# A change to a kernel

A Trainium2 kernel in raw Bass. Each change is traced through the code before it is run; then its result is given, and at the end why.

## The inputs

From the reference program:

~~~python
kernel_name = 'mk_early_fusion_d2_tok_img768_r4_f1f5f2'
~~~

The reference program's inputs, by name, type and shape:

~~~text
x: float32 [16, 3, 96, 96]
txt: float32 [16, 512, 192]
L0_tok_ln_w: float32 [3, 96, 96]
L0_tok_ln_b: float32 [3, 96, 96]
L0_tok_conv_w: float32 [3, 3, 1, 1]
L0_tok_conv_b: float32 [3]
L0_tok_proj_w: float32 [192, 768]
L0_tok_proj_b: float32 [192]
L0_tok_pos_emb: float32 [1, 36, 192]
L0_attn_W_qkv: float32 [192, 576]
L0_attn_W_proj: float32 [192, 192]
L0_attn_b_proj: float32 [192]
L0_attn_proj_mat: float32 [44, 16]
L0_ffn_Wqk: float32 [192, 384]
L0_ffn_bqk: float32 [384]
L0_ffn_Wv: float32 [3, 192, 64]
L0_ffn_bv: float32 [3, 64]
L0_ffn_conv_w: float32 [64, 1, 3]
L0_ffn_conv_b: float32 [64]
L0_ffn_glob: float32 [4, 64]
L0_ffn_pos_bias: float32 [64, 64]
L0_ffn_Wg1: float32 [192, 32]
L0_ffn_bg1: float32 [32]
L0_ffn_Wg2: float32 [32, 3]
L0_ffn_bg2: float32 [3]
L0_ffn_Wp: float32 [192, 192]
L0_ffn_bp: float32 [192]
L1_attn_wq: float32 [192, 192]
L1_attn_bq: float32 [192]
L1_attn_wk: float32 [192, 192]
L1_attn_bk: float32 [192]
L1_attn_wv: float32 [192, 192]
L1_attn_bv: float32 [192]
L1_attn_wo: float32 [192, 192]
L1_attn_bo: float32 [192]
L1_attn_th1_w: float32 [12, 12]
L1_attn_th1_b: float32 [12]
L1_attn_th2_w: float32 [12, 12]
L1_attn_th2_b: float32 [12]
L1_ffn_Ws: float32 [192, 9]
L1_ffn_bs: float32 [9]
L1_ffn_W1: float32 [9, 192, 768]
L1_ffn_b1: float32 [9, 768]
L1_ffn_W2: float32 [9, 768, 192]
L1_ffn_b2: float32 [9, 192]
~~~

## The kernel

This version passes the check below. Parts that the changes do not touch are left out, as marked.

~~~python
from contextlib import ExitStack
import concourse.bass as bass
from concourse import mybir
from concourse.alu_op_type import AluOpType as ALU
ACT = mybir.ActivationFunctionType
AX = mybir.AxisListType
F32, I32, U32 = mybir.dt.float32, mybir.dt.int32, mybir.dt.uint32
B = 16
IMG, PATCH, CH = 96, 16, 3
SIDE = IMG // PATCH
NPATCH = SIDE * SIDE
PIX = CH * PATCH * PATCH
NTXT = 512
N = NPATCH + NTXT
R = 110
T = 5
NP = R * T
LAST = N - R * (T - 1)
D = 192
C = 96
KC = D // C
# ... lines 22 to 28 stand in the diff
E1 = 9
FF = 768
# ... lines 31 to 44 left out
PC = 64
NC = D // PC
# ... lines 47 to 56 left out
        self.sem, self.per, self.first = nc.alloc_semaphore(name), per, int(primed)
# ... lines 58 to 66 left out
        self.sem, self.first = nc.alloc_semaphore(name), first
# ... lines 68 to 71 left out
class Chain:
    def __init__(self, eng, marks, turn):
        self.eng, self.marks, self.turn, self.n = eng, marks, turn, 0
    def __call__(self, ins):
        self.n += 1
        ins.then_inc(self.marks.sem, 1)
        self.eng.wait_ge(self.marks.sem, self.marks.now(self.turn, self.n))
# ... lines 79 to 84 left out
def chunked(w):
    return w.rearrange("(c p) n -> p c n", c=KC)
def row(v):
    return v.rearrange("(a n) -> a n", a=1)
def setup(k, A):
    nc = k.nc
    k.wide = nc.alloc_sbuf_tensor("X", [128, B * T, D], F32)
    k.X = k.wide[0:R]
    k.ident = nc.alloc_sbuf_tensor("ident", [128, 128], F32)
# ... lines 94 to 96 left out
    k.PS = nc.alloc_psum_tensor("PS", [128, 8, 512], F32)
def early_weights(k, pf_ctx, ga_ctx):
    nc = k.nc
    def sb(ctx, name, shape):
        return ctx.enter_context(nc.sbuf_tensor("w_" + name, shape, F32, side="right"))
    k.pf, k.ga = Core(), Core()
    pf, ga = k.pf, k.ga
    ga.wqk = sb(ga_ctx, "ga_wqk", [C + 1, KC, 2 * D])
    ga.wv = sb(ga_ctx, "ga_wv", [C + 1, KC, D])
    ga.wg1 = sb(ga_ctx, "ga_wg1", [C + 1, KC, HID])
    ga.wg2 = sb(ga_ctx, "ga_wg2", [HID + 1, E0])
    ga.wpa = sb(ga_ctx, "ga_wpa", [2 * HD0, D])
# ... lines 109 to 116 stand in the diff
    pf.eps = sb(pf_ctx, "pf_eps", [128, 1])
def late_weights(k, ctx):
    nc = k.nc
    def sb(name, shape):
        return ctx.enter_context(nc.sbuf_tensor("w_" + name, shape, F32))
# ... lines 122 to 132 left out
def patch_tokens(k, A):
    nc, X, PS = k.nc, k.X, k.PS
    KP = PIX // 128
    G3 = 3
    W3 = G3 * NPATCH
    NG3 = -(-B // G3)
# ... lines 139 to 147 stand in the diff
        cw = sb("cw", [128, CH * CH])
# ... lines 149 to 157 left out
        xT = sb("xT", [128, 2, KP, W3])
# ... lines 159 to 161 left out
        sq = sb("sq", [W3, NG3])
# ... lines 163 to 166 left out
        def sem(name):
            return nc.alloc_semaphore("tk_" + name)
        proj_in, w_in, ln_in, text_in = sem("proj_in"), sem("w_in"), sem("ln_in"), sem("text_in")
        img_in = [sem(f"img_in{j}") for j in range(G3)]
        zeroed, empty, filled, made = sem("zeroed"), sem("empty"), sem("filled"), sem("made")
        step, offset, biased, posted = sem("step"), sem("offset"), sem("biased"), sem("posted")
# ... lines 173 to 181 stand in the diff
        NGA = 16 * (4 * 2 + 2 * E0 + 2 + 2 + 3 + 2)
        with nc.Block() as block:
# ... lines 184 to 194 left out
            def product(pe, g):
# ... lines 196 to 198 left out
                for q in range(KP):
                    ins = pe.matmul(PS[0:W3, 4 + g % 2, 0:D], xT[:, g % 2, q, :], weff[:, q, :], start=q == 0, stop=q == KP - 1)
# ... lines 201 to 213 stand in the diff
                    s = slice(j * NPATCH, (j + 1) * NPATCH)
                    sp.dma_start(posb[s], A["L0_tok_pos_emb"][0]).then_inc(w_in, 16)
                for j in range(G3):
# ... lines 217 to 225 stand in the diff
                sp.dma_start(X[NPATCH:R, 0::T, :], txt[0:R - NPATCH]).then_inc(text_in, 16)
# ... lines 227 to 230 left out
                for src, n, dst in ((0, 128, 0), (D, 128, 128), (128, 64, 256), (D + 128, 64, 320)):
                    sp.dma_start(ga.wqk[0:C, :, dst:dst + n], chunked(A["L0_ffn_Wqk"])[:, :, src:src + n]).then_inc(ga_in, 16)
                    sp.dma_start(ga.wqk[C:C + 1, KC - 1, dst:dst + n], row(A["L0_ffn_bqk"])[:, src:src + n]).then_inc(ga_in, 16)
                for e in range(E0):
                    sp.dma_start(ga.wv[0:C, :, e * HD0:(e + 1) * HD0], chunked(A["L0_ffn_Wv"][e])).then_inc(ga_in, 16)
                    sp.dma_start(ga.wv[C:C + 1, KC - 1, e * HD0:(e + 1) * HD0], row(A["L0_ffn_bv"][e])).then_inc(ga_in, 16)
                sp.dma_start(ga.wg1[0:C], chunked(A["L0_ffn_Wg1"])).then_inc(ga_in, 16)
                sp.dma_start(ga.wg1[C:C + 1, KC - 1, :], row(A["L0_ffn_bg1"])).then_inc(ga_in, 16)
                sp.dma_start(ga.wg2[0:HID], A["L0_ffn_Wg2"]).then_inc(ga_in, 16)
                sp.dma_start(ga.wg2[HID:HID + 1], row(A["L0_ffn_bg2"])).then_inc(ga_in, 16)
                sp.dma_start(ga.wpa[:], A["L0_ffn_Wp"][0:2 * HD0]).then_inc(ga_in, 16)
                sp.dma_start(ga.wpb[0:HD0], A["L0_ffn_Wp"][2 * HD0:D]).then_inc(ga_in, 16)
                sp.dma_start(ga.wpb[HD0:HD0 + 1], row(A["L0_ffn_bp"])).then_inc(ga_in, 16)
# ... lines 244 to 250 stand in the diff
                act.wait_ge(empty, 1)
                for j in range(G3):
# ... lines 253 to 270 stand in the diff
                        act.wait_ge(turned, g - 1)
                    act.activation(xn[:, g % 2, :], img[:, g, :], ACT.Identity, bias=shift[:, g:g + 1], scale=rstd[:, g:g + 1]) \
                       .then_inc(centred, 1)
                    if g:
                        take_turned(act, g - 1)
# ... lines 276 to 282 stand in the diff
                pool.memset(k.mhalf[:], -0.5)
# ... lines 284 to 287 left out
                pool.affine_select(out=mean_of[:], in_=mean_of[:], compare_op=ALU.is_ge, fill=0.0, base=NPATCH - 1,
                                   pattern=[[NPATCH, G3], [0, NPATCH]], channel_multiplier=-1).then_inc(made, 1)
                pool.affine_select(out=k.ident[:], in_=k.ident[:], compare_op=ALU.not_equal, fill=1.0,
                                   base=0, pattern=[[-1, 128]], channel_multiplier=1).then_inc(made, 1)
                pool.affine_select(out=k.causal[:], in_=k.causal[:], compare_op=ALU.is_ge, fill=NEG,
                                   base=0, pattern=[[-1, R]], channel_multiplier=1)
                pool.memset(own[:], 1.0).then_inc(owned, 1)
                pool.memset(pf.epsrow[:], 0.0).then_inc(owned, 1)
                pool.memset(pf.eps[:], 1e-4)
                pool.wait_ge(owned, 2)
                pool.affine_select(out=own[:, 0:1], in_=own[:, 0:1], compare_op=ALU.is_gt, fill=0.0, base=M,
                                   pattern=[[0, 1]], channel_multiplier=-1).then_inc(owned, 1)
                pool.affine_select(out=own[:, 1:2], in_=own[:, 1:2], compare_op=ALU.is_ge, fill=0.0, base=-M,
                                   pattern=[[0, 1]], channel_multiplier=1).then_inc(owned, 1)
# ... lines 302 to 309 left out
                pool.wait_ge(ga_in, NGA)
# ... lines 311 to 315 left out
            def _(dve):
# ... lines 317 to 352 left out
                dve.tensor_tensor(mv[:, :, 1], mv[:, :, 1], sq[:], ALU.add).then_inc(stats, 1)
# ... lines 354 to 362 left out
                for g in range(NG3):
# ... lines 364 to 366 left out
                    dve.tensor_tensor(xn[:, g % 2, :], xn[:, g % 2, :], lnb[:], ALU.add).then_inc(normed, 1)
# ... lines 368 to 394 stand in the diff
                ins.then_inc(biased, 1)
                pe.wait_ge(made, 2)
# ... lines 397 to 403 stand in the diff
                        pe.wait_ge(xT_in, g - 1)
                    bank = 2 * (g % 2)
                    for q in range(KP):
                        ins = pe.transpose(PS[:, bank + q // 3, q % 3 * W3:(q % 3 + 1) * W3], xn[:, g % 2, q * 128:(q + 1) * 128],
                                           k.ident[0:W3, 0:W3])
# ... lines 409 to 412 left out
class Norm:
# ... lines 414 to 416 left out
        def sb(n, shape):
            return ctx.enter_context(nc.sbuf_tensor(name + n, shape, F32))
# ... lines 419 to 423 left out
        self.xT = sb("xT", [C + 1, KC, NP])
# ... lines 425 to 451 left out
    def pe(self, pe, b):
        PS, ident = self.k.PS, self.k.ident
# ... lines 454 to 460 left out
    def act(self, act, b):
        PS, W = self.k.PS, (T - 1) * R
        for c in range(KC):
            act.wait_ge(self.turned.sem, self.turned.now(b, c + 1))
            act.activation(self.xT[0:C, c, 0:W], PS[0:C, c, 0:W], ACT.Copy).then_inc(self.xT_ready.sem, 1)
        act.wait_ge(self.turned.sem, self.turned.now(b, 3))
        act.activation(self.xT[0:C, :, W:NP], PS[0:C, 2, 0:KC * R].rearrange("p (c n) -> p c n", c=KC), ACT.Copy) \
           .then_inc(self.xT_ready.sem, 1)
def kin(c):
    return C + 1 if c == KC - 1 else C
# ... lines 471 to 483 stand in the diff
        def sb(name, shape):
            return ctx.enter_context(nc.sbuf_tensor("pf_" + name, shape, F32))
        st = sb("st", [R, NT, 6])
        mv = sb("mv", [R, NT, 2])
        ve = sb("ve", [R, B, T])
# ... lines 489 to 495 stand in the diff
        stab = sb("stab", [128, B])
        scale = sb("scale", [128, B])
        gmax = sb("gmax", [128, 1])
        w = sb("w", [R, B, T, H])
        e = sb("e", [R, RING, PAIRS, PW])
# ... lines 501 to 505 left out
        mq = sb("mq", [R, 2, H])
        dq = sb("dq", [R, 2, H])
# ... lines 508 to 512 left out
        def sem(name):
            return nc.alloc_semaphore("pf_" + name)
        stat, aggr, var, powed, xn_in = (sem(n) for n in ("stat", "aggr", "var", "powed", "xn_in"))
# ... lines 516 to 526 stand in the diff
        KSTEPS = (NT + LAG) // 2 + 3
        def pair(s):
# ... lines 529 to 531 left out
        def slot(u):
            return (u // T) % 3
        def cols(u):
            return slice(u % T * R, u % T * R + R)
        def qslot(u):
            return (B + u // T) % 3
        with nc.Block() as block:
            @block.sync
            def _(sp):
                def load(i):
                    g = B + i - 3
                    if g < B:
                        sp.wait_ge(kprod, T * (g + 1))
                    else:
                        sp.wait_ge(qprod, T * (g - B + 1))
# ... lines 547 to 552 left out
                for b in range(B):
# ... lines 554 to 556 left out
                    sp.dma_start(spill[b], xT[0:PC, b % 3].rearrange("p c n -> p (c n)")).then_inc(spilled[b % 3], 16)
# ... lines 558 to 576 left out
            def _(dve):
# ... lines 578 to 597 left out
                def weigh(u):
                    if 0 <= u < NT:
                        dve.wait_ge(wexp, u // T + 1)
                        vv = v1[:, u % RING]
                        dve.tensor_tensor(vv[:, :, 0:W34].rearrange("p j (a d) -> p j a d", d=HV),
                                          vv[:, :, W34:VW].rearrange("p j (a d) -> p j a d", d=HV),
                                          w[:, u // T, u % T].rearrange("p (j a) -> p j a", a=2).unsqueeze(3)
                                          .broadcast_to([R, PAIRS, 2, HV]), ALU.mult) \
# ... lines 606 to 616 stand in the diff
                for u in range(T):
                    aggregate(u)
# ... lines 619 to 624 left out
                for s in range(KSTEPS):
                    u0, u1 = 2 * s, 2 * s + 1
                    for b in images_at(s, LAG - 2):
                        dve.wait_ge(stabbed, b + 1)
                        dve.wait_ge(kdiag, T * (b + 1))
# ... lines 630 to 644 left out
                    for b in images_at(s, 4):
                        dve.wait_ge(kmax, T * (b + 1))
                        dve.tensor_reduce(top[:, b:b + 1], low[:, T * b:T * b + T], AX.X, ALU.min).then_inc(lowest, 1)
                        dve.wait_ge(lowest, b + 1)
                        dve.tensor_scalar(top[:, b:b + 1], top[:, b:b + 1], -1.0, None, ALU.mult).then_inc(topped, 1)
                    for b in images_at(s - 1, T - 1 + LAG):
                        dve.wait_ge(rawc, b + 1)
                        dve.tensor_tensor(kvo[:, b], raw[0:2 * M, b % 2, :, 0:W34],
                                          own34[:].unsqueeze(1).broadcast_to([2 * M, PAIRS, W34]), ALU.mult).then_inc(kvown, 1)
                    for b in images_at(s - 2, T - 1 + LAG):
                        dve.wait_ge(vsum, b + 1)
                        dve.tensor_tensor(vso[:, b], PS[0:2 * M, VB + b % 2, 0:PAIRS * W34].rearrange("p (j x) -> p j x", x=W34),
                                          own34[:].unsqueeze(1).broadcast_to([2 * M, PAIRS, W34]), ALU.mult).then_inc(vsown, 1)
                dve.wait_ge(stabbed, B)
                dve.tensor_reduce(gmax[:], stab[:], AX.X, ALU.max).then_inc(gm, 1)
                dve.wait_ge(gm, 1)
                dve.tensor_scalar(scale[:], stab[:], gmax[:], None, ALU.subtract).then_inc(gsub, 1)
                def heads(a):
                    return a.rearrange("p (h m) -> p h m", m=M)
# ... lines 664 to 676 stand in the diff
                    dve.tensor_tensor(f[:, u % 4, :].rearrange("p (a h m) -> p a h m", a=2, m=M), dash,
                                      dq[:, u % 2, :].rearrange("p (a h) -> p a h", a=2).unsqueeze(3)
                                      .broadcast_to([R, 2, HC, M]), ALU.subtract).then_inc(qsub, 1)
                def divide(u):
                    if 0 <= u < NT:
                        on = PS[0:R, NB, 0:H * HV].rearrange("p (h x) -> p h x", x=HV)
                        dve.wait_ge(num, u + 1)
                        dve.reciprocal(zq[:, u % 2, :], on[:, :, HD]).then_inc(recip, 1)
# ... lines 685 to 687 left out
                        dve.tensor_tensor(o[:, u % 2, :].rearrange("p (h d) -> p h d", d=HD), on[:, :, 0:HD],
                                          zq[:, u % 2, :].unsqueeze(2).broadcast_to([R, H, HD]), ALU.mult).then_inc(o_in, 1)
# ... lines 690 to 711 left out
            def _(act):
                def take(u):
                    if u < NT:
                        b = u // T
                        act.wait_ge(turned, u + 1)
                        if u % T == 0 and b >= 3:
                            act.wait_ge(spilled[b % 3], 16 * (b // 3))
                            act.wait_ge(kprod, T * (b - 2))
                        act.activation(xT[:, slot(u), :, cols(u)], PS[:, XB + u % 2, 0:NC * R].rearrange("p (c n) -> p c n", c=NC),
                                       ACT.Copy).then_inc(xT_in, 1)
# ... lines 722 to 734 stand in the diff
                    act.activation(e[0:r, u % RING, :, 0:2 * M].rearrange("p (a j) m -> p a j m", a=2),
                                   PS[0:r, p:p + 2, 0:HM].rearrange("p a (j m) -> p a j m", m=2 * M), ACT.Exp,
                                   bias=low[0:r, u:u + 1], scale=-1.0).then_inc(kexp, 1)
                take(0)
                take(1)
                for s in range(KSTEPS):
                    u0, u1 = 2 * s, 2 * s + 1
                    for b in images_at(s, LAG - 2):
                        act.wait_ge(warg, b + 1)
                        act.activation(w[:, b], w[:, b], ACT.Exp, scale=-1.0).then_inc(wexp, 1)
                    for b in images_at(s - 1, T - 1 + LAG):
# ... lines 746 to 749 left out
                        act.activation(raw[:, b % 2], PS[0:PW, VB + b % 2, 0:PAIRS * VW].rearrange("p (j x) -> p j x", x=VW), ACT.Copy) \
# ... lines 751 to 770 stand in the diff
                def features(u):
                    if 0 <= u < NT:
# ... lines 773 to 775 left out
                        act.activation(fT[:, u % 2].rearrange("p (c j) n -> p c j n", c=KC),
                                       PS[0:2 * M, TB:TB + 2, 0:HC // 2 * R].rearrange("p c (j n) -> p c j n", n=R), ACT.Identity,
                                       bias=eps[0:2 * M, :]).then_inc(fT_in, 1)
                def outputs(u):
                    if 0 <= u < NT:
# ... lines 781 to 783 left out
                        act.activation(oT[0:C, u % 2], PS[0:C, YB, 0:KC * R].rearrange("p (c n) -> p c n", c=KC), ACT.Copy) \
                           .then_inc(oT_in, 1)
# ... lines 786 to 791 stand in the diff
                    if a < NT:
# ... lines 793 to 799 left out
            def _(pe):
                def turn(u):
                    if u < NT:
                        pe.wait_ge(xn_in, u + 1)
                        if u >= 2:
                            pe.wait_ge(xT_in, u - 1)
                        for c in range(NC):
                            ins = pe.transpose(PS[:, XB + u % 2, c * R:(c + 1) * R],
                                               xn[:, u % 4, c].rearrange("p a n -> p (a n)"), ident[0:R, 0:R])
                        ins.then_inc(turned, 1)
                def keys(u):
                    p = KB0 + 2 * (u % 2)
# ... lines 812 to 823 stand in the diff
                        r = rows(t)
# ... lines 825 to 832 left out
                turn(0)
                turn(1)
                for s in range(KSTEPS):
# ... lines 836 to 845 stand in the diff
                        pe.matmul(PS[0:2 * M, VB + b % 2, 0:PAIRS * W34], epsrow[:], raw[:, b % 2, :, W34:VW], start=True, stop=True) \
                          .then_inc(vsum, 1)
                def queries(u):
                    p = QB0 + 2 * (u % 2)
                    if u % T == 0:
                        pe.wait_ge(loaded[u // T % 3], 32 * (u // T // 3 + 1))
                    if u >= 2:
# ... lines 853 to 864 stand in the diff
                        if u >= 1:
                            pe.wait_ge(fT_in, u)
                        for j in range(PAIRS):
                            ins = pe.transpose(PS[0:2 * M, TB + j // 3, j % 3 * R:(j % 3 + 1) * R],
# ... lines 869 to 897 left out
                for s in range(STEPS + 2):
                    a, b = 2 * s, 2 * s + 1
                    if a < NT:
                        queries(a)
# ... lines 902 to 909 stand in the diff
                    project(b - 4)
def gated_attention(k, A):
    nc, X, PS, ident = k.nc, k.X, k.PS, k.ident
    SCALE = HD0 ** -0.5
    HALF = NP // 2
    PAIRS, KINDS = B // 2, 3
# ... lines 916 to 920 left out
    with ExitStack() as ctx:
        def sb(name, shape):
            return ctx.enter_context(nc.sbuf_tensor("ga_" + name, shape, F32))
        wqk, wv, wg1, wg2, wpa, wpb, cw, cb = (k.ga.wqk, k.ga.wv, k.ga.wg1, k.ga.wg2, k.ga.wpa, k.ga.wpb, k.ga.cw, k.ga.cb)
# ... lines 925 to 935 left out
        xT = sb("xT", [C + 1, 2, KC, NP])
# ... lines 937 to 959 left out
        def sem(name):
            return nc.alloc_semaphore("ga_" + name)
# ... lines 962 to 973 left out
        def keys(t):
            return min((t + 1) * R, N)
# ... lines 976 to 993 left out
        def pieces(n):
# ... lines 995 to 1026 left out
        with nc.Block() as block:
# ... lines 1028 to 1130 left out
            def _(dve):
# ... lines 1132 to 1154 left out
                def take(n, piece):
                    kind, i, j = piece
                    p = n // STEP + 1
                    m = number[n, piece]
                    bank = MISC[m % 2]
                    if kind == "E":
                        dve.wait_ge(given[m % 2], m // 2 + 1)
                        if p >= 2 and j == 0:
                            dve.wait_ge(score, STEP * (p - 1))
                        nn = HALF if j == 0 else N - HALF
                        half = slice(i * HD0, (i + 1) * HD0)
                        dve.tensor_copy(q2[half, p % 2, j * HALF:j * HALF + nn], PS[0:HD0, bank, 0:nn])
                        dve.tensor_copy(k2[half, p % 2, j * HALF:j * HALF + nn], PS[HD0:128, bank, 0:nn]).then_inc(taken[m % 2], 1)
                    if kind == "L":
                        dve.wait_ge(given[m % 2], m // 2 + 1)
                        lg = PS[0:R, bank, 0:2 * T * E0].rearrange("p (t e) -> p t e", e=E0)
                        base = 15 * p
                        dve.tensor_reduce(gm[:], lg, AX.X, ALU.max).then_inc(gate, 1)
                        dve.wait_ge(gate, base + 1)
                        dve.tensor_tensor(gd[:], lg, wide(gm), ALU.subtract).then_inc(taken[m % 2], 1)
# ... lines 1175 to 1283 left out
            def _(act):
                def take(n, piece):
# ... lines 1286 to 1354 left out
            def _(pe):
# ... lines 1356 to 1359 left out
                def give(n, piece):
# ... lines 1361 to 1366 left out
                    def half(wc, rows_out):
# ... lines 1368 to 1401 left out
                def turn(m, u):
                    t = place(m)[1]
                    pe.wait_ge(scaled, 2 * m + u + 1)
                    if m or u:
                        pe.wait_ge(turned_in, 2 * m + u)
                    for kt in range(min(t + 1, 4)):
                        ins = pe.transpose(PS[0:R, TB, kt * R:(kt + 1) * R], P[:, m % 4, u, kt * R:(kt + 1) * R], ident[0:R, 0:R])
                    ins.then_inc(turned, 1)
# ... lines 1410 to 1492 left out
def talking_heads(k, A, logits, tokens, turned, wz, bz):
    nc, X, PS, ident = k.nc, k.X, k.PS, k.ident
    HALF, HK = NP // 2, N // 2
    NT = B * NTILE
# ... lines 1497 to 1502 left out
    with ExitStack() as ctx:
        def sb(name, shape):
            return ctx.enter_context(nc.sbuf_tensor("th_" + name, shape, F32))
# ... lines 1506 to 1510 left out
        xT = sb("xT", [C + 1, KC, NP])
        rT = sb("rT", [C + 1, KC, NP])
        qT = sb("qT", [128, 2, NC, NP])
        kT = sb("kT", [128, 2, NC, HK])
# ... lines 1515 to 1523 left out
        def sem(name):
            return nc.alloc_semaphore("th_" + name)
# ... lines 1526 to 1568 left out
        with nc.Block() as block:
# ... lines 1570 to 1617 left out
            def _(dve):
# ... lines 1619 to 1668 left out
                def take(part, im, u):
                    bank = 2 * (u % SB)
                    dve.wait_ge(done[part[0]], count(part, im))
                    if part == "Y03":
                        xt = X[:, im * T:im * T + 4, :].rearrange("p (a t) d -> p a (t d)", a=2)
                        ins = dve.tensor_tensor(xt, PS[0:R, bank:bank + 2, 0:2 * D], xt, ALU.add)
                    elif part == "Y4":
                        xt = X[:, im * T + 4, :]
                        ins = dve.tensor_tensor(xt, PS[0:R, bank, 0:D], xt, ALU.add)
                    elif part[0] == "Q":
                        if im >= 2:
                            dve.wait_ge(qg_in, (im - 1) * NTILE)
                        for s in range(2):
                            ins = dve.tensor_copy(qT[s * PC:(s + 1) * PC, im % 2, int(part[1]), 0:HALF], PS[0:PC, bank, 0:HALF])
                    elif part[0] == "K":
                        if im >= 2:
                            dve.wait_ge(score, (im - 1) * NTILE)
                        if part == "K01":
                            ins = dve.tensor_copy(kT[:, im % 2, 0:2], PS[:, bank:bank + 2, 0:HK])
                        else:
                            if im >= 2:
                                dve.wait_ge(done["L"], count("L", im - 2))
                            ins = dve.tensor_copy(kT[:, im % 2, 2], PS[:, bank, 0:HK])
                    else:
                        ins = dve.tensor_copy(logits[:, im * T:(im + 1) * T, :],
                                              PS[0:R, bank, HK:HK + T * E1].rearrange("p (t e) -> p t e", e=E1))
                    ins.then_inc(taken[part[0]], 1)
# ... lines 1696 to 1735 left out
            def _(act):
# ... lines 1737 to 1744 left out
                def take(part, im, u):
                    bank = 2 * (u % SB)
                    act.wait_ge(done[part[0]], count(part, im))
                    if part[0] == "V":
                        if im == 1:
                            act.wait_ge(cleared, 32)
                        if im >= 2:
                            act.wait_ge(pv, (im - 1) * GROUPS)
                        if part == "V03":
                            ins = act.activation(v[:, im % 2, 0:4, :, 0:HD].rearrange("p (a t) h d -> p a (t h) d", a=2),
                                                 PS[0:R, bank:bank + 2, 0:2 * D].rearrange("p a (t d) -> p a t d", d=HD), ACT.Copy)
                        else:
                            ins = act.activation(v[:, im % 2, 4, :, 0:HD], PS[0:R, bank + 1, 0:D].rearrange("p (h d) -> p h d", d=HD),
                                                 ACT.Copy)
                    else:
                        W = (T - 1) * R
                        to = xT if part[0] == "X" else rT
                        if part == "Xb" and im:
                            act.wait_ge(done["V"], count("V03", im - 1))
                        if part == "Ra" and im:
                            act.wait_ge(done["L"], count("L", im - 1))
                            act.wait_ge(kept, 16 * im)
                        if part[1] == "a":
                            ins = act.activation(to[0:C, :, 0:W], PS[0:C, bank:bank + 2, 0:W], ACT.Copy)
                        else:
                            ins = act.activation(to[0:C, :, W:NP], PS[0:C, bank + 1, 0:KC * R].rearrange("p (c n) -> p c n", c=KC),
                                                 ACT.Copy)
                    ins.then_inc(taken[part[0]], 1)
# ... lines 1773 to 1798 left out
            def _(pe):
                def turn(bank, part, im):
                    if part[0] == "X":
                        pe.wait_ge(xn_in, T * im + (1 if part == "Xb" else T))
                    elif part == "Ra":
                        pe.wait_ge(ra_in, im + 1)
                    else:
                        pe.wait_ge(rn_in, im + 1)
                    for t in range(T - 1) if part[1] == "a" else (T - 1,):
                        for c in range(KC):
                            o, at = (bank + c, t * R) if t < T - 1 else (bank + 1, c * R)
                            ins = pe.transpose(PS[0:C, o, at:at + R], xn[:, t, c * C:(c + 1) * C], ident[0:R, 0:R])
                    return ins
# ... lines 1812 to 1896 left out
def experts(k, A, out, late):
    nc, X, PS, ident = k.nc, k.X, k.PS, k.ident
    NT, HT, HALF = B * T, B * T // 2, NP // 2
# ... lines 1900 to 1903 left out
    with ExitStack() as ctx:
        def sb(name, shape, dt=F32, side="left"):
            return ctx.enter_context(nc.sbuf_tensor("ex_" + name, shape, dt, side=side))
# ... lines 1907 to 1928 left out
        def sem(name):
            return nc.alloc_semaphore("ex_" + name)
        with ExitStack() as first:
# ... lines 1932 to 1967 left out
            made, masked, routed, exped, counted, done, slotted = (sem(n) for n in ("made", "masked", "routed", "exped", "counted",
# ... lines 1969 to 2343 left out
def build(nc, A, out, stages=99):
# ... lines 2345 to 2347 left out
    pf_ctx, ga_ctx, late = ExitStack(), ExitStack(), ExitStack()
# ... lines 2349 to 2391 left out
~~~

## The check

Each version is built for the chip and then run in the instruction-level simulator with its race detector on. The run must end, and the outputs must be finite and agree with the reference within bounds. A version can fail by a data race, a semaphore race, a deadlock, NaN or inf, wrong values, a read of memory that it has not written, or a refusal by the build. The simulator fills memory that was never written with NaN and refuses most reads of bytes that still belong to an earlier tile.

## Change 1, to the kernel above

~~~diff
--- before.py
+++ after.py
@@ -22,7 +22,9 @@
 H = 12
 HD = D // H
 M = 44
+PIECE = 64
 HM = H * M // KC
+HQ4 = PIECE // HD
 E0 = 3
 HD0 = D // E0
 HID = 32
@@ -109,8 +111,10 @@
     ga.wpb = sb(ga_ctx, "ga_wpb", [HD0 + 1, D])
     ga.cw = sb(ga_ctx, "ga_cw", [HD0, 3])
     ga.cb = sb(ga_ctx, "ga_cb", [HD0, 1])
-    pf.wK = sb(pf_ctx, "pf_wK", [128, NC, HM + D])
-    pf.wQ = sb(pf_ctx, "pf_wQ", [128, NC, HM + C])
+    pf.wK = sb(pf_ctx, "pf_wK", [128, NC, 256])
+    pf.wQ = sb(pf_ctx, "pf_wQ", [128, NC, 128])
+    pf.feat = sb(pf_ctx, "pf_feat", [128, HQ4 * M])
+    pf.sums = sb(pf_ctx, "pf_sums", [128, HQ4])
     pf.wp = sb(pf_ctx, "pf_wp", [C + 1, KC, D])
     pf.own34 = sb(pf_ctx, "pf_own34", [2 * M, 2 * (HD + 1)])
     pf.epsrow = sb(pf_ctx, "pf_epsrow", [2 * M + 1, 2 * M])
@@ -139,9 +143,7 @@
     with ExitStack() as ctx:
         def sb(name, shape):
             return ctx.enter_context(nc.sbuf_tensor("tk_" + name, shape, F32))
-        feat = sb("feat", [C, HM])
-        wqk = sb("wqk", [C, KC, 2 * D])
-        wT = sb("wT", [C, 2, KC, NC, 2 * PC])
+        own8 = sb("own8", [128, 8])
         own = sb("own", [2 * M, 2])
         projT = sb("projT", [128, KP, D])
         weff = sb("weff", [128, KP, D])
@@ -173,9 +175,9 @@
         stats, averaged, varied, powed, shifted = sem("stats"), sem("averaged"), sem("varied"), sem("powed"), sem("shifted")
         centred, scaled, normed = sem("centred"), sem("scaled"), sem("normed")
         turned, xT_in, prod, added, placed = sem("turned"), sem("xT_in"), sem("prod"), sem("added"), sem("placed")
-        ez, feat_in, wqk_in, pf_in, ga_in = (sem(n) for n in ("ez", "feat_in", "wqk_in", "pf_in", "ga_in"))
-        owned, turned_w, wT_in, folded, folded_in = (sem(n) for n in ("owned", "turned_w", "wT_in", "folded", "folded_in"))
-        HC, PAIRS, HV = H // KC, H // 2, HD + 1
+        ez, pf_in, ga_in = (sem(n) for n in ("ez", "pf_in", "ga_in"))
+        owned, eighths = sem("owned"), sem("eighths")
+        PAIRS, HV = H // 2, HD + 1
         PW = 2 * M + 1
         pieces = A["L0_attn_W_qkv"].rearrange("(c p) n -> p c n", p=PC)
         pf, ga = k.pf, k.ga
@@ -201,13 +203,10 @@
                 ins.then_inc(prod, 1)
             @block.sync
             def _(sp):
-                sp.dma_start(wqk[:], chunked(A["L0_attn_W_qkv"])[:, :, 0:2 * D]).then_inc(wqk_in, 16)
                 sp.dma_start(cw[:], row(A["L0_tok_conv_w"].rearrange("o c y x -> (o c y x)"))
                              .broadcast_to([128, CH * CH])).then_inc(proj_in, 16)
                 sp.dma_start(projT[:], A["tok_proj_wT"].rearrange("(q p) n -> p q n", p=128)).then_inc(proj_in, 16)
                 sp.wait_ge(ez, 1)
-                for h in range(HC):
-                    sp.dma_start(feat[h * HD:(h + 1) * HD, h * M:(h + 1) * M], A["attn_proj_matT"]).then_inc(feat_in, 16)
                 sp.dma_start(cb[:], row(A["L0_tok_conv_b"]).broadcast_to([128, CH])).then_inc(w_in, 16)
                 sp.dma_start(pb[:], row(A["L0_tok_proj_b"]).broadcast_to([W3, D])).then_inc(w_in, 16)
                 for j in range(G3):
@@ -217,9 +216,14 @@
                     s = slice(j * NPATCH, (j + 1) * NPATCH)
                     sp.dma_start(lnw[s], A["tok_ln_w_patches"]).then_inc(ln_in, 16)
                     sp.dma_start(lnb[s], A["tok_ln_b_patches"]).then_inc(ln_in, 16)
+                for h in range(2 * HQ4):
+                    sp.dma_start(pf.feat[h * HD:(h + 1) * HD, h % HQ4 * M:(h % HQ4 + 1) * M], A["attn_proj_matT"]).then_inc(pf_in, 16)
                 for a in range(2):
-                    sp.dma_start(pf.wK[a * PC:(a + 1) * PC, :, HM:HM + D], pieces[:, :, (1 + a) * D:(2 + a) * D]).then_inc(pf_in, 16)
-                    sp.dma_start(pf.wQ[a * PC:(a + 1) * PC, :, HM:HM + C], pieces[:, :, a * C:(a + 1) * C]).then_inc(pf_in, 16)
+                    sp.dma_start(pf.wK[0:PC, :, a * PIECE:(a + 1) * PIECE], pieces[:, :, D + a * C:D + a * C + PIECE]).then_inc(pf_in, 16)
+                    sp.dma_start(pf.wQ[0:PC, :, a * PIECE:(a + 1) * PIECE], pieces[:, :, a * C:a * C + PIECE]).then_inc(pf_in, 16)
+                sp.dma_start(pf.wK[0:PC, :, 128:256], pieces[:, :, D + PIECE:2 * D]).then_inc(pf_in, 16)
+                sp.dma_start(pf.wK[PC:128, :, 0:D], pieces[:, :, 2 * D:3 * D]).then_inc(pf_in, 16)
+                sp.dma_start(pf.wQ[PC:128, :, 0:128], pieces[:, :, PIECE:D]).then_inc(pf_in, 16)
                 sp.dma_start(pf.wp[0:C], chunked(A["L0_attn_W_proj"])).then_inc(pf_in, 16)
                 sp.dma_start(pf.wp[C:C + 1, KC - 1, :], row(A["L0_attn_b_proj"])).then_inc(pf_in, 16)
                 txt = A["txt"].rearrange("b n d -> n b d")
@@ -244,7 +248,7 @@
                 sp.dma_start(ga.cw[:], A["L0_ffn_conv_w"].rearrange("d a w -> d (a w)")).then_inc(ga_in, 16)
                 sp.dma_start(ga.cb[:], A["L0_ffn_conv_b"].rearrange("(d a) -> d a", a=1)).then_inc(ga_in, 16)
                 sp.wait_ge(text_in, 16 * T)
-                sp.wait_ge(pf_in, 16 * 6)
+                sp.wait_ge(pf_in, 16 * (9 + 2 * HQ4))
                 sp.wait_ge(ga_in, NGA)
             @block.scalar
             def _(act):
@@ -253,18 +257,6 @@
                     n = len(range(j, B, G3))
                     act.dma_start(img[j * NPATCH:(j + 1) * NPATCH, 0:n, :],
                                   A["x_patches"][j::G3].rearrange("b p n -> p b n")).then_inc(img_in[j], 16)
-                for q in range(2):
-                    act.wait_ge(turned_w, q + 1)
-                    for a in range(2):
-                        ins = act.activation(wT[:, q, :, :, a * PC:(a + 1) * PC].rearrange("p a c n -> p (a c) n"),
-                                             PS[0:C, 6 + q, 0:KC * D].rearrange("p (x n) -> p x n", n=PC), ACT.Copy)
-                    ins.then_inc(wT_in, 1)
-                for q in range(2):
-                    w, sign = ((pf.wQ, 0.5), (pf.wK, -0.5))[q]
-                    for a in range(2):
-                        act.wait_ge(folded, 2 * q + a + 1)
-                        s = slice(a * PC, (a + 1) * PC)
-                        act.activation(w[s, :, 0:HM], PS[s, 3 * a:3 * a + 3, 0:HM], ACT.Copy, scale=sign).then_inc(folded_in, 1)
                 act.wait_ge(shifted, 1)
                 for g in range(NG3):
                     if g >= 2:
@@ -276,7 +268,7 @@
                 take_turned(act, NG3 - 1)
             @block.gpsimd
             def _(pool):
-                pool.memset(feat[:], 0.0).then_inc(ez, 1)
+                pool.memset(pf.feat[:], 0.0).then_inc(ez, 1)
                 pool.memset(mean_of[:], 1.0 / NPATCH).then_inc(filled, 1)
                 pool.memset(k.ident[:], 0.0).then_inc(filled, 1)
                 pool.memset(k.causal[:], 0.0).then_inc(filled, 1)
@@ -368,27 +360,14 @@
                     if g:
                         place(dve, g - 1)
                 place(dve, NG3 - 1)
+                dve.wait_ge(made, 2)
+                dve.tensor_reduce(own8[:], k.ident[:].rearrange("p (h d) -> p h d", d=HD), AX.X, ALU.add).then_inc(eighths, 1)
+                dve.wait_ge(eighths, 1)
+                dve.tensor_tensor(pf.sums[:], own8[:, 0:HQ4], own8[:, HQ4:2 * HQ4], ALU.add)
                 dve.wait_ge(owned, 4)
                 dve.tensor_copy(pf.own34[:].rearrange("p (a d) -> p a d", d=HV), own[:].unsqueeze(2).broadcast_to([2 * M, 2, HV]))
             @block.tensor
             def _(pe):
-                pe.wait_ge(made, 2)
-                pe.wait_ge(wqk_in, 16)
-                for q in range(2):
-                    for c in range(KC):
-                        for ci in range(KC):
-                            ins = pe.transpose(PS[0:C, 6 + q, c * D + ci * C:c * D + (ci + 1) * C],
-                                               wqk[:, ci, q * D + c * C:q * D + (c + 1) * C], k.ident[0:C, 0:C])
-                    ins.then_inc(turned_w, 1)
-                pe.wait_ge(feat_in, 16 * HC)
-                for q in range(2):
-                    pe.wait_ge(wT_in, q + 1)
-                    for a in range(2):
-                        if q:
-                            pe.wait_ge(folded_in, a + 1)
-                        for c in range(NC):
-                            ins = pe.matmul(PS[:, 3 * a + c, 0:HM], wT[:, q, a, c, :], feat[:], start=True, stop=True)
-                        ins.then_inc(folded, 1)
                 pe.wait_ge(offset, 1)
                 for q in range(KP):
                     ins = pe.matmul(PS[0:W3, 6, 0:D], cbw[:, q, :], projT[:, q, :], start=q == 0, stop=q == KP - 1)
@@ -397,7 +376,6 @@
                 pe.wait_ge(stats, 1)
                 pe.matmul(PS[0:W3, 7, 0:2 * NG3], mean_of[:].rearrange("p j n -> p (j n)"), mv[:].rearrange("p g a -> p (g a)"),
                           start=True, stop=True).then_inc(averaged, 1)
-                pe.wait_ge(folded_in, 4)
                 for g in range(NG3):
                     pe.wait_ge(normed, g + 1)
                     if g >= 2:
@@ -471,13 +449,15 @@
 def performer(k, A):
     nc, X, PS, ident = k.nc, k.X, k.PS, k.ident
     EPS, HC, PAIRS = 1e-4, H // KC, H // 2
-    HALF = 0.125 ** 0.5
+    HALF = 0.5 ** 0.5
+    KT, DG = HM, 490
     NT = B * T
     LAG, RING = 10, 12
     KB0, QB0, XB, VB = 0, 0, 4, 6
     TB, NB, YB = 4, 6, 7
     PW, HV = 2 * M + 1, HD + 1
     W34, VW = 2 * HV, 4 * HV
+    feat, sums = k.pf.feat, k.pf.sums
     wK, wQ, wp, own34, epsrow, eps = k.pf.wK, k.pf.wQ, k.pf.wp, k.pf.own34, k.pf.epsrow, k.pf.eps
     spill = nc.dram_tensor("pf_spill", (B, PC, NC * NP), F32, kind="Internal").ap()
     with ExitStack() as ctx:
@@ -489,7 +469,8 @@
         rstd = sb("rstd", [R, B, T])
         xn = sb("xn", [R, 4, NC, 2, PC])
         xT = sb("xT", [128, 3, NC, NP])
-        sq = sb("sq", [R, 4, D])
+        kT = sb("kT", [128, 2, 2 * R])
+        sq = sb("sq", [128, 2, 2 * R])
         diag = sb("diag", [R, NT, H])
         low = sb("low", [128, NT])
         top = sb("top", [128, B])
@@ -516,11 +497,12 @@
         turned, xT_in = (sem(n) for n in ("turned", "xT_in"))
         spilled = [sem(f"spilled{i}") for i in range(3)]
         loaded = [sem(f"loaded{i}") for i in range(3)]
+        kT_in, v_in, kdash, qT_in, qdash = (sem(n) for n in ("kT_in", "v_in", "kdash", "qT_in", "qdash"))
         kprod, ksq, kmax, kexp, kdiag = (sem(n) for n in ("kprod", "ksq", "kmax", "kexp", "kdiag"))
         lowest, topped, stabbed, warg, wexp = (sem(n) for n in ("lowest", "topped", "stabbed", "warg", "wexp"))
         weighted, kvacc, rawc, kvown, vsum, vsown = (sem(n) for n in ("weighted", "kvacc", "rawc", "kvown", "vsum", "vsown"))
         filled, ready, gm, gsub, gexp = (sem(n) for n in ("filled", "ready", "gm", "gsub", "gexp"))
-        qprod, qsq, qmax, qdiag, qadd, qsub, qexp = (sem(n) for n in ("qprod", "qsq", "qmax", "qdiag", "qadd", "qsub", "qexp"))
+        qprod, qsq, qmax, qadd, qsub, qexp = (sem(n) for n in ("qprod", "qsq", "qmax", "qadd", "qsub", "qexp"))
         fturn, fT_in, kvmade, num, recip, o_in = (sem(n) for n in ("fturn", "fT_in", "kvmade", "num", "recip", "o_in"))
         oturn, oT_in, yprod, xadd = (sem(n) for n in ("oturn", "oT_in", "yprod", "xadd"))
         STEPS = NT // 2
@@ -606,11 +588,10 @@
                            .then_inc(weighted, 1)
                 def peak(u):
                     p = KB0 + 2 * (u % 2)
-                    dve.wait_ge(ksq, u + 1)
+                    dve.wait_ge(kdash, u + 1)
                     dve.tensor_reduce(low[0:rows(u % T), u:u + 1], PS[0:rows(u % T), p:p + 2, 0:HM], AX.XY, ALU.min) \
                        .then_inc(kmax, 1)
-                    dve.tensor_reduce(diag[:, u, :], sq[:, u % 4, :].rearrange("p (h d) -> p h d", d=HD), AX.X, ALU.add) \
-                       .then_inc(kdiag, 1)
+                    dve.tensor_copy(diag[:, u, :].rearrange("p (a h) -> p a h", a=2), PS[0:R, p:p + 2, DG:DG + HC]).then_inc(kdiag, 1)
                 dve.wait_ge(filled, 4)
                 for u in range(T):
                     stats(u)
@@ -664,13 +645,11 @@
                 def features(u):
                     p = QB0 + 2 * (u % 2)
                     dash = PS[0:R, p:p + 2, 0:HM].rearrange("p a (h m) -> p a h m", m=M)
-                    dve.wait_ge(qsq, u + 1)
+                    dve.wait_ge(qdash, u + 1)
                     dve.tensor_reduce(mq[:, u % 2, :].rearrange("p (a h) -> p a h", a=2), dash, AX.X, ALU.max).then_inc(qmax, 1)
-                    dve.tensor_reduce(dq[:, u % 2, :], sq[:, u % 4, :].rearrange("p (h d) -> p h d", d=HD), AX.X, ALU.add) \
-                       .then_inc(qdiag, 1)
                     dve.wait_ge(qmax, u + 1)
-                    dve.wait_ge(qdiag, u + 1)
-                    dve.tensor_tensor(dq[:, u % 2, :], dq[:, u % 2, :], mq[:, u % 2, :], ALU.add).then_inc(qadd, 1)
+                    dve.tensor_tensor(dq[:, u % 2, :].rearrange("p (a h) -> p a h", a=2), PS[0:R, p:p + 2, DG:DG + HC],
+                                      mq[:, u % 2, :].rearrange("p (a h) -> p a h", a=2), ALU.add).then_inc(qadd, 1)
                     dve.wait_ge(qadd, u + 1)
                     if u >= 4:
                         dve.wait_ge(fturn, u - 3)
@@ -722,13 +701,13 @@
                 def keys(u):
                     p = KB0 + 2 * (u % 2)
                     act.wait_ge(kprod, u + 1)
+                    act.activation(kT[:, u % 2, :], PS[:, p, KT:KT + 2 * R], ACT.Copy, scale=-0.5).then_inc(kT_in, 1)
                     if u >= RING:
                         act.wait_ge(kvacc, u - RING + 1)
-                    if u >= 4:
-                        act.wait_ge(kdiag, u - 3)
                     act.activation(v1[:, u % RING, :, W34:VW].rearrange("p j (a d) -> p j a d", d=HV)[:, :, :, 0:HD],
-                                   PS[0:R, p + 1, HM:HM + D].rearrange("p (j a d) -> p j a d", a=2, d=HD), ACT.Copy)
-                    act.activation(sq[:, u % 4, :], PS[0:R, p, HM:HM + D], ACT.Square, scale=HALF).then_inc(ksq, 1)
+                                   PS[0:R, p + 1, HM:HM + D].rearrange("p (j a d) -> p j a d", a=2, d=HD), ACT.Copy).then_inc(v_in, 1)
+                    act.wait_ge(kT_in, u + 1)
+                    act.activation(sq[:, u % 2, :], kT[:, u % 2, :], ACT.Square, scale=HALF).then_inc(ksq, 1)
                 def raise_keys(u):
                     p, r = KB0 + 2 * (u % 2), rows(u % T)
                     act.wait_ge(kmax, u + 1)
@@ -751,20 +730,21 @@
                            .then_inc(rawc, 1)
                     if u0 < NT:
                         keys(u0)
+                        take(u0 + 2)
+                        keys(u1)
+                        take(u1 + 2)
                         raise_keys(u0)
-                        keys(u1)
-                        take(u0 + 2)
-                        take(u1 + 2)
                         raise_keys(u1)
                 act.wait_ge(gsub, 1)
                 act.activation(scale[:], scale[:], ACT.Exp).then_inc(gexp, 1)
-                def square(u):
+                def queries(u):
                     p = QB0 + 2 * (u % 2)
                     act.wait_ge(qprod, u + 1)
-                    if u >= 4:
-                        act.wait_ge(qdiag, u - 3)
-                    act.activation(sq[:, u % 4, :].rearrange("p (a n) -> p a n", a=2), PS[0:R, p:p + 2, HM:HM + C], ACT.Square,
-                                   scale=HALF).then_inc(qsq, 1)
+                    act.activation(kT[:, u % 2].rearrange("p (a n) -> p a n", a=2), PS[:, p:p + 2, KT:KT + R], ACT.Copy, scale=0.5) \
+                       .then_inc(qT_in, 1)
+                def square(u):
+                    act.wait_ge(qT_in, u + 1)
+                    act.activation(sq[:, u % 2, :], kT[:, u % 2, :], ACT.Square, scale=HALF).then_inc(qsq, 1)
                 def raise_queries(u):
                     act.wait_ge(qsub, u + 1)
                     act.activation(f[:, u % 4, :], f[:, u % 4, :], ACT.Exp).then_inc(qexp, 1)
@@ -786,6 +766,8 @@
                 for s in range(STEPS + 2):
                     a, b = 2 * s, 2 * s + 1
                     if a < NT:
+                        queries(a)
+                        queries(b)
                         square(a)
                         square(b)
                     outputs(a - 4)
@@ -812,12 +794,49 @@
                     pe.wait_ge(xT_in, u + 1)
                     if u >= 2:
                         pe.wait_ge(kexp, u - 1)
-                    for c in range(NC):
-                        for a in range(2):
-                            half = slice(a * PC, (a + 1) * PC)
-                            ins = pe.matmul(PS[0:R, p + a, 0:HM + D], xT[half, slot(u), c, cols(u)], wK[half, c, :],
-                                            start=c == 0, stop=c == NC - 1)
-                    ins.then_inc(kprod, 1)
+                    if u >= 2:
+                        pe.wait_ge(kdiag, u - 1)
+                    def key(i, c):
+                        return pe.matmul(PS[:, p, KT + i * R:KT + (i + 1) * R], wK[0:PC, c, i * 128:(i + 1) * 128], xT[0:PC, slot(u), c, cols(u)],
+                                         start=c == 0, stop=c == NC - 1)
+                    def value(c):
+                        pe.matmul(PS[0:R, p + 1, HM:HM + D], xT[PC:128, slot(u), c, cols(u)], wK[PC:128, c, 0:D],
+                                  start=c == 0, stop=c == NC - 1)
+                    key(0, 0)
+                    value(0)
+                    key(0, 1)
+                    key(0, 2)
+                    value(1)
+                    key(1, 0)
+                    key(1, 1)
+                    value(2)
+                    key(1, 2).then_inc(kprod, 1)
+                def dashes(p, u):
+                    for a in range(2):
+                        s = slice(a * PIECE, (a + 1) * PIECE)
+                        pe.matmul(PS[0:R, p + a, 0:HQ4 * M], kT[s, u % 2, 0:R], feat[s, :], start=True, stop=True)
+                    for a in range(2):
+                        s = slice(a * 96, a * 96 + 32)
+                        ins = pe.matmul(PS[0:R, p + a, HQ4 * M:HM], kT[s, u % 2, R:2 * R], feat[s, a * 2 * M:(a + 1) * 2 * M],
+                                        start=True, stop=True)
+                    return ins
+                def squares(p, u):
+                    for a in range(2):
+                        s = slice(a * PIECE, (a + 1) * PIECE)
+                        pe.matmul(PS[0:R, p + a, DG:DG + HQ4], sq[s, u % 2, 0:R], sums[s, :], start=True, stop=True)
+                    for a in range(2):
+                        s = slice(a * 96, a * 96 + 32)
+                        ins = pe.matmul(PS[0:R, p + a, DG + HQ4:DG + HC], sq[s, u % 2, R:2 * R], sums[s, 2 * a:2 * a + 2],
+                                        start=True, stop=True)
+                    return ins
+                def key_features(u):
+                    if u < NT:
+                        p = KB0 + 2 * (u % 2)
+                        pe.wait_ge(kT_in, u + 1)
+                        pe.wait_ge(v_in, u + 1)
+                        dashes(p, u)
+                        pe.wait_ge(ksq, u + 1)
+                        squares(p, u).then_inc(kdash, 1)
                 def gather(u):
                     if 0 <= u < NT:
                         b, t = u // T, u % T
@@ -836,10 +855,13 @@
                     u0, u1 = 2 * s, 2 * s + 1
                     if u0 < NT:
                         keys(u0)
+                        turn(u0 + 2)
                         keys(u1)
-                        turn(u0 + 2)
                         turn(u1 + 2)
+                        key_features(u0)
                     gather(u0 - LAG)
+                    if u1 < NT:
+                        key_features(u1)
                     gather(u1 - LAG)
                     for b in images_at(s - 1, T - 1 + LAG):
                         pe.wait_ge(rawc, b + 1)
@@ -853,12 +875,19 @@
                         pe.wait_ge(qsub, u - 1)
                     else:
                         pe.wait_ge(kexp, NT - 1 + u)
+                        pe.wait_ge(kdiag, NT - 1 + u)
                     for c in range(NC):
                         for a in range(2):
                             half = slice(a * PC, (a + 1) * PC)
-                            ins = pe.matmul(PS[0:R, p + a, 0:HM + C], xT[half, qslot(u), c, cols(u)], wQ[half, c, :],
+                            ins = pe.matmul(PS[:, p + a, KT:KT + R], wQ[half, c, :], xT[half, qslot(u), c, cols(u)],
                                             start=c == 0, stop=c == NC - 1)
                     ins.then_inc(qprod, 1)
+                def query_features(u):
+                    p = QB0 + 2 * (u % 2)
+                    pe.wait_ge(qT_in, u + 1)
+                    dashes(p, u)
+                    pe.wait_ge(qsq, u + 1)
+                    squares(p, u).then_inc(qdash, 1)
                 def turn_features(u):
                     if 0 <= u < NT:
                         pe.wait_ge(qexp, u + 1)
@@ -902,8 +931,12 @@
                         queries(b)
                     turn_outputs(a - 4)
                     turn_features(a - 2)
+                    if a < NT:
+                        query_features(a)
                     numerators(b - 4)
                     project(a - 4)
+                    if a < NT:
+                        query_features(b)
                     turn_features(b - 2)
                     turn_outputs(b - 4)
                     numerators(a - 2)
~~~

### Trace

1. Hunks in order.
- Constants: PIECE=64, HQ4=4 (HD=16, HM=264).
- Weights: `pf.wK` becomes [128,3,256], `pf.wQ` [128,3,128]; new `pf.feat` [128,176] and `pf.sums` [128,4].
- `patch_tokens` buffers: `feat`, `wqk`, `wT` go; `own8` arrives. Semaphores for folding go; `eighths` arrives.
- SP: feature DMAs go to `pf.feat`, weight DMAs are split, and the `pf_in` total changes.
- ACT, PE: the folding on banks 0-7 and the `folded_in` waits go.
- Pool, DVE: memset of `pf.feat`; `own8` and `sums` are built.
- Performer: KT=264, DG=490, `kT` new, `sq` reshaped, new semaphores.
- DVE: `peak` and `features` read diagonals from PSUM.
- ACT: `keys` copies kT and v, then squares; step order changes; `queries` is new.
- PE: `keys`, `dashes`, `squares`, `key_features`, `query_features`, and both loops.

2. Does `pf_in` reach its wait? Feature DMAs 2*4=8, the `a` loop 4, three more weight DMAs, two for `wp`: 17. The wait is 16*(9+8)=16*17. Equal.

3. Is `pf.feat` zeroed before its blocks land? `pool.memset(pf.feat[:], 0.0).then_inc(ez, 1)` precedes `sp.wait_ge(ez, 1)`, and the DMAs follow on SP. For h=0..7 the rows are 16h..16h+15 and the columns (h%4)*44 onward, all disjoint. `own8` reads `k.ident` after `made` 2, which Pool's select on `k.ident` supplies. `sums` is read from `own8` after `eighths` 1. Row p holds a one in column (p//16)%4. Its reader is in a later Block, as with `own34`.

4. Does removing the folding free something that was protected? `pe.wait_ge(folded_in, 4)` protected banks 0-5 from the ACT reads of folded weights; those reads are gone too. The bias matmul is still behind `offset`, and `mean_of` and `ident` are still behind `pe.wait_ge(made, 2)`. No orphaned wait among the printed lines.

5. Head layout. wK columns 0:64 hold key dims 0..63 (heads 0-3), 64:128 dims 96..159 (heads 6-9), 128:256 dims 64..191. Piece 1 therefore has heads 4,5 in rows 0..31 and heads 10,11 in rows 96..127. `dashes` uses rows `a*96:a*96+32` with feature columns 0:88 and 88:176. Rows 96..127 of `feat` were filled by h=6,7 at columns 88..175. `sums[s, 2*a:2*a+2]` matches as well. Query columns follow the same layout. wK[64:128,:,192:256] is unwritten, but `value` reads only 0:D.

6. Scaling: kT is -0.5k, qT is 0.5q. The square uses HALF²=0.5, giving 0.125k². Before it was HALF²=0.125 on the unscaled value. The same number; values agree.

7. PSUM columns: kT uses 264..483 of bank p, v uses 264..455 of bank p+1, diagonals 490..495. All are below 512. Could interleaved groups lose bits? key(0,0..2) finishes in bank p before key(1,0) starts there; value(0..2) sits alone in bank p+1. Could two row tiles hit one bank together? Key rows 0-63 go to bank p, value rows 64-127 to p+1. In `dashes`, bank p takes rows 0-63 then 0-31, bank p+1 takes rows 64-127 then 96-127, so consecutive users of a bank share array rows. `squares` repeats that. No problem of distinct row tiles.

8. Buffer reuse for kT and sq, two slots. ACT writes kT(u) after `kprod` u+1. PE issues keys(2) after key_features(0), and keys(3) after key_features(1). The Trainium skill's TensorE page states that MATMULs complete in program order, so `kprod` 3 implies dashes and squares of u=0 are over. The query loop: queries(2) comes after query_features(0). At the turn of phases, queries(0) waits `kexp` 79 and `kdiag` 79, covering u=78; queries(1) waits for 80 of each, covering u=79. Closed.

9. PE against the readers of its banks. At u=2, keys waits `kexp` 1 and `kdiag` 1, so u=0's Exp and diagonal copy are over. Before `dashes`, PE waits both `kT_in` and `v_in`. Before `squares`, `ksq` waits on SBUF work only. PE is ordered with both reader engines.

10. ACT against DVE on the same banks. DVE in `peak(u)`: the `tensor_reduce(low...)` increments `kmax`, and only then comes `dve.tensor_copy(diag..., PS[0:R, p:p+2, DG:DG + HC]).then_inc(kdiag, 1)`. ACT in `raise_keys(u)`: `act.wait_ge(kmax, u + 1)`, then the Exp over `PS[0:r, p:p+2, 0:HM]`. Is anything between that wait and the Exp? The hunk ends at the wait (old line 734) and the Exp is the next line (735). So only `kmax` stands there.
For u=0: `kmax`=1 releases ACT on banks 0 and 1, partitions 0..109, while DVE reads columns 490..495 of banks 0 and 1 on the same partitions. `kdiag`=1 is awaited by PE at u=2, not by this Exp. For u=39 the banks are 2 and 3, with the same pattern. For u=79 r is 108, and the pair is again 2 and 3.
Before the change the diagonal came from `sq` in SBUF, so the old `peak` had no second PSUM read.

11. Do disjoint columns or read-only access excuse it? The Trainium skill's PSUM page says a ScalarE read with a VectorE read in one bank and quadrant raises the collision, disjoint columns included, and returns wrong data. It is an unordered bank conflict. Bytes do not overlap, so a checker that looks only at byte-level write hazards would stay silent.

12. Query side: ACT copies qT, PE writes dash and squares after `qT_in` and `qsq`, then DVE reads after `qdash`. ACT's Exp there works on `f` in SBUF. The max, add and subtract are all DVE. `qsub` guards reuse. The add has one PSUM input and one SBUF input, which is legal. No conflict.

13. Deadlock. PE now issues turn(u0+2) and turn(u1+2) before key_features(u0), and gather(u0-LAG) before key_features(u1). DVE's `peak` now waits `kdash`. If DVE normalised or weighed those units after the peak, a cycle would form; DVE's order there (630-644) is left out. The query loop's DVE order is left out too. ACT's printed order (keys, take, keys, take, raise, raise) fits PE's. No cycle is shown.

14. Space: wK shrinks by 2400 bytes and wQ by 2784; feat and sums add 720; kT adds 1760 and sq loses 1312. The total shrinks.

15. Weighing: layout, counts, scaling and reuse close. The riskiest new access is the diagonal copy from PSUM beside ACT's Exp in the same two banks, with no line ordering them. It arises at the first key tile. The doubt is whether the detector counts a conflict between two reads. Hidden DVE order leaves a smaller risk of deadlock. The forecast is a PSUM bank conflict, with moderate confidence.

Verdict before the run: it fails with a data race (chance of passing: 45 in 100).

### Result

The version failed with a data race.

~~~text
PsumBankConflict: PSUM bank conflict (core 0): Activation READ(PS) and the earlier DVE READ(PS) both use PSUM bank 0, partitions 0-31, and nothing orders them: the earlier instruction is DVE instruction #97 and engine Activation is only synchronized with DVE instructions through #96.
Prior Instruction I-703 : DVE TensorCopy out=[dt.float32@pf_diag_set:[[960, 110], [1, 12]]] in=[dt.float32@PS_set+490:[[4096, 110], [512, 2], [1, 6]]]  update:S[pf_kdiag]++1
Current Instruction I-2851 : ACT Activation wait:S[pf_kmax]>=1 out=[dt.float32@pf_e_set:[[6408, 110], [89, 6], [1, 88]]] in=[dt.float32@PS_set:[[4096, 110], [512, 2], [1, 264]], dt.float32@pf_low_set:[[80, 110], [1, 1]], -1, 0] func=ActivationFunctionType.Exp  update:S[pf_kexp]++1
~~~

## Trying a fix

Step 10 found this. DVE #97, I-703, is the `diag` copy that raises `pf_kdiag`; the Activation `Exp`, I-2851, waits only for `pf_kmax` and so is synchronized through #96. Both read bank 0. The `Exp` in `raise_keys` must also await `kdiag`.

~~~diff
--- before.py
+++ after.py
@@ -712,4 +712,5 @@
                     p, r = KB0 + 2 * (u % 2), rows(u % T)
                     act.wait_ge(kmax, u + 1)
+                    act.wait_ge(kdiag, u + 1)
                     act.activation(e[0:r, u % RING, :, 0:2 * M].rearrange("p (a j) m -> p a j m", a=2),
                                    PS[0:r, p:p + 2, 0:HM].rearrange("p a (j m) -> p a j m", m=2 * M), ACT.Exp,
~~~

The count `u + 1` of `kdiag` is reached only when the copy of tile u has ended, so both DVE reads precede the Exp for every u. No wait stands between the reduce and the copy, so the new wait adds no cycle. The query side already hands its banks over through `qT_in`, `qdash` and `qsub`. A fault hidden behind the first stop, in the left-out DVE order or in later numerics, remains the smaller risk. Chance of passing: 85 in 100.

The patched version passed the check.

The run confirms that the added wait removes the reported conflict and that the rest of the change passes in the simulator; the patched version was not run on a chip. The patch cures the fault. It gives up the overlap of the Exp with the diagonal copy. The `kmax` wait is now implied by the `kdiag` wait.

## Why change 1 failed

The rule is on the Trainium skill's PSUM page: a ScalarE read and a VectorE read of one bank and quadrant at the same time collide, and mostly return wrong data. Before the change the second operation in `peak` reduced `sq` in SBUF, so `kmax` covered DVE's last PSUM read there. On a chip the two reads could return wrong data whenever they overlap; how often they do here was not measured.

The trace in hindsight. Steps 10 and 11 decided it, and both hold. Recounted: `pf_in` 17 increments of 16, diagonal columns 490..495, 108 rows at u=79, and a net of minus 4016 bytes per partition over the tensors that step 14 lists all hold.

The result settles the doubt in step 15: the checker does count two reads. Step 13 left deadlock open because DVE's order was left out; the patched version keeps the same order of PE and ACT instructions, adds one wait on ACT and ended its run, so that doubt closes for the simulator.

To carry over. When a change adds a read of a PSUM bank, check that a semaphore orders that read against every access by another engine to the same bank and 32-partition quadrant. A wait that covers only an earlier read of the bank is not enough, and reads in disjoint columns count too.
